# Splitting the second step's outer products between the Pool and Vector engines in the kernel's opening phase

A Trainium2 kernel in raw Bass, reviewed for correctness before it was run.

## The reference

~~~python
import numpy as np
import jax
import jax.numpy as jnp
def _softmax(x, axis=-1):
    return jax.nn.softmax(x, axis=axis)
def _gelu(x):
    return jax.nn.gelu(x, approximate=True)
def _silu(x):
    return jax.nn.silu(x)
def _sigmoid(x):
    return jax.nn.sigmoid(x)
def _layernorm(x, axis=-1, eps=1e-05):
    m = jnp.mean(x, axis=axis, keepdims=True)
    v = jnp.var(x, axis=axis, keepdims=True)
    return (x - m) / jnp.sqrt(v + eps)
def _scatter_add(tgt, idx, src, axis=0):
    return tgt.at[idx].add(src)
def _segment_sum(src, seg, n):
    return jax.ops.segment_sum(src, seg, n)
kernel_name = 'mk_xattn_ffn_d1_seqx_r4_fa3e8d'
def setup_inputs(seed: int=0):
    np.random.seed(seed)
    _w = jnp.asarray
    def _rec_inputs():
        import jax
        import jax.numpy as jnp
        _rk = jax.random.key(seed)
        x = -0.0002928 + 1 * jax.random.normal(jax.random.fold_in(_rk, 1), (8, 256, 512), jnp.float32)
        _lenS = 256 - jax.random.randint(jax.random.fold_in(_rk, 7), (8,), 0, max(1, 256 // 4) + 1, jnp.int32)
        _lenS2 = 256 - jax.random.randint(jax.random.fold_in(_rk, 8), (8,), 0, max(1, 256 // 4) + 1, jnp.int32)
        fside_S2_0 = -0.00337071 + 1.01897 * jax.random.normal(jax.random.fold_in(_rk, 11), (256,), jnp.float32)
        _ctx_2048P = jax.random.normal(jax.random.fold_in(_rk, 12), (8, 16, 512), jnp.float32)
        _ctx_2048c = jax.random.dirichlet(jax.random.fold_in(_rk, 512), 0.3 * jnp.ones((16,), jnp.float32), (8, 256))
        _ctx_2048t = jnp.einsum('bsk,bkd->bsd', _ctx_2048c, _ctx_2048P)
        _ctx_2048t = _ctx_2048t * jax.lax.rsqrt(jnp.mean(jnp.square(_ctx_2048t)) + 1e-12) * 0.953939
        ctx_2048 = 0.000675642 + 1.00031 * (_ctx_2048t + 0.3 * jax.random.normal(jax.random.fold_in(_rk, 612), (8, 256, 512), jnp.float32))
        return (x, fside_S2_0, ctx_2048)
    x, fside_S2_0, ctx_2048 = _rec_inputs()
    def _L0_xattn_setup():
        import jax, jax.numpy as jnp
        import numpy as np
        key = jax.random.key(seed)
        ks = jax.random.split(key, 5)
        B, D, L, NH = (2, 256, 512, 8)
        H = D // NH
        return {'v': jax.random.normal(ks[0], (B, D, L), jnp.float32), 'k': jax.random.normal(ks[1], (H, L), jnp.float32) * 0.1, 'bias': jax.random.normal(ks[2], (D,), jnp.float32), 'x1': jax.random.normal(ks[3], (B, D, L), jnp.float32), 'x2': jax.random.normal(ks[4], (B, D, L), jnp.float32), 'num_heads': NH}
    _L0_xattn_all = _L0_xattn_setup()
    _L0_xattn_in = {k: v for k, v in _L0_xattn_all.items() if k in ('k',)}
    del _L0_xattn_all
    def _L0_ffn_setup():
        import jax, jax.numpy as jnp
        import numpy as np
        HIDDEN = 512
        N_EXPERTS = 8
        N_SHARED = 2
        TOP_K = 2
        MOE_FF = 352
        SHARED_FF = N_SHARED * MOE_FF
        SCALE = 2.5
        BATCH, SEQ = (2, 256)
        key = jax.random.key(seed)
        ks = jax.random.split(key, 8)
        s = 0.02
        return {'hidden_states': jax.random.normal(ks[0], (BATCH, SEQ, HIDDEN), jnp.float32), 'gate_w': jax.random.normal(ks[1], (N_EXPERTS, HIDDEN), jnp.float32) * s, 'shared_wg': jax.random.normal(ks[2], (SHARED_FF, HIDDEN), jnp.float32) * s, 'shared_wu': jax.random.normal(ks[3], (SHARED_FF, HIDDEN), jnp.float32) * s, 'shared_wd': jax.random.normal(ks[4], (HIDDEN, SHARED_FF), jnp.float32) * s, 'exp_wg': jax.random.normal(ks[5], (N_EXPERTS, MOE_FF, HIDDEN), jnp.float32) * s, 'exp_wu': jax.random.normal(ks[6], (N_EXPERTS, MOE_FF, HIDDEN), jnp.float32) * s, 'exp_wd': jax.random.normal(ks[7], (N_EXPERTS, HIDDEN, MOE_FF), jnp.float32) * s}
    _L0_ffn_all = _L0_ffn_setup()
    _L0_ffn_in = {k: v for k, v in _L0_ffn_all.items() if k in ('gate_w', 'shared_wg', 'shared_wu', 'shared_wd', 'exp_wg', 'exp_wu', 'exp_wd')}
    del _L0_ffn_all
    return {'x': x, 'fside_S2_0': fside_S2_0, 'ctx_2048': ctx_2048, 'L0_xattn_k': _L0_xattn_in['k'], 'L0_ffn_gate_w': _L0_ffn_in['gate_w'], 'L0_ffn_shared_wg': _L0_ffn_in['shared_wg'], 'L0_ffn_shared_wu': _L0_ffn_in['shared_wu'], 'L0_ffn_shared_wd': _L0_ffn_in['shared_wd'], 'L0_ffn_exp_wg': _L0_ffn_in['exp_wg'], 'L0_ffn_exp_wu': _L0_ffn_in['exp_wu'], 'L0_ffn_exp_wd': _L0_ffn_in['exp_wd']}
def reference(x, fside_S2_0, ctx_2048, L0_xattn_k, L0_ffn_gate_w, L0_ffn_shared_wg, L0_ffn_shared_wu, L0_ffn_shared_wd, L0_ffn_exp_wg, L0_ffn_exp_wu, L0_ffn_exp_wd):
    import jax
    import jax.numpy as jnp
    def _L0_xattn_ref(v, k, bias, x1, x2, num_heads):
        import jax, jax.numpy as jnp
        import numpy as np
        B, D, L = v.shape
        H = D // num_heads
        fft_size = 2 * L
        vr = v.reshape(B, H, num_heads, L)
        x1r = x1.reshape(B, H, num_heads, L)
        x2r = x2.reshape(B, H, num_heads, L)
        kv = vr[:, :, :, None, :] * x2r[:, :, None, :, :]
        k_f = jnp.fft.rfft(k.astype(jnp.float32), n=fft_size)
        y = jnp.fft.irfft(jnp.fft.rfft(kv, n=fft_size) * k_f[None, :, None, None, :], n=fft_size)[..., :L]
        skip = bias.astype(jnp.float32).reshape(H, num_heads)[None, :, :, None, None]
        y = y + kv * skip
        out = jnp.einsum('bhijl,bhil->bhjl', y, x1r)
        return out.reshape(B, D, L)
    def _L0_ffn_ref(hidden_states, gate_w, shared_wg, shared_wu, shared_wd, exp_wg, exp_wu, exp_wd):
        import jax, jax.numpy as jnp
        import numpy as np
        HIDDEN = 512
        N_EXPERTS = 8
        N_SHARED = 2
        TOP_K = 2
        MOE_FF = 352
        SHARED_FF = N_SHARED * MOE_FF
        SCALE = 2.5
        BATCH, SEQ = (2, 256)
        B, S, D = hidden_states.shape
        T = B * S
        xf = hidden_states.reshape(T, D)
        scores = jax.nn.sigmoid(xf @ gate_w.T)
        topk_w, topk_idx = jax.lax.top_k(scores, TOP_K)
        topk_w = topk_w / (topk_w.sum(axis=-1, keepdims=True) + 1e-20)
        topk_w = topk_w * SCALE
        shared_out = jax.nn.silu(xf @ shared_wg.T) * (xf @ shared_wu.T) @ shared_wd.T
        h = jax.nn.silu(jnp.einsum('td,efd->etf', xf, exp_wg)) * jnp.einsum('td,efd->etf', xf, exp_wu)
        all_out = jnp.einsum('etf,edf->etd', h, exp_wd)
        picked = all_out[topk_idx, jnp.arange(T)[:, None]]
        routed_out = (topk_w[..., None] * picked).sum(axis=1)
        return (shared_out + routed_out).reshape(B, S, D)
    x = x + _L0_xattn_ref(_layernorm(x, axis=-1), L0_xattn_k, fside_S2_0, ctx_2048, ctx_2048, 8)
    x = x + _L0_ffn_ref(_layernorm(x, axis=-1), L0_ffn_gate_w, L0_ffn_shared_wg, L0_ffn_shared_wu, L0_ffn_shared_wd, L0_ffn_exp_wg, L0_ffn_exp_wu, L0_ffn_exp_wd)
    return x
_drawn_inputs = setup_inputs
def setup_inputs(seed=0):
    import zlib
    import numpy as np
    out = dict(_drawn_inputs(seed))
    spreads = {}
    factors = {'L0_ffn_gate_w': 5.244,
     'L0_ffn_shared_wg': 5.792,
     'L0_ffn_shared_wu': 5.672,
     'L0_ffn_shared_wd': 5.672,
     'L0_ffn_exp_wg': 4.618,
     'L0_ffn_exp_wu': 4.499,
     'L0_ffn_exp_wd': 4.514}
    for name, (base, spread) in spreads.items():
        noise = np.random.default_rng([zlib.crc32(name.encode()), seed]).standard_normal(out[name].shape)
        drawn = base * np.exp(spread * noise) if base else spread * noise
        out[name] = jnp.asarray(drawn.astype(out[name].dtype))
    for name, factor in factors.items():
        out[name] = (out[name] * factor).astype(out[name].dtype)
    return out
~~~

## The kernel before

This version passed the check below.

Parts that the change does not touch are left out, as marked.

~~~python
from contextlib import ExitStack
import concourse.bass as bass
from concourse import mybir
ALU = mybir.AluOpType
ACT = mybir.ActivationFunctionType
AX_X = mybir.AxisListType.X
F32 = mybir.dt.float32
F16 = mybir.dt.float16
I32 = mybir.dt.int32
U32 = mybir.dt.uint32
P = 128
B, S, L = 8, 256, 512
NH = 8
H = S // NH
LB = L // P
HG = 8
G = H // HG
RG = HG * NH
TG = B * RG
Q = TG // P
T = B * S
COLS = B * NH * NH
E = 8
FF = 352
FK = -(-FF // P)
SFF = 704
SM = -(-SFF // P)
HALF = SFF % P
SH_GU = LB * 2 * SFF
SH_W = SH_GU + SM * L
SH_PIECE = 1024
SH_PIECES = -(-SH_W // SH_PIECE)
EX_W = 2 * LB * FF + FK * L
EX_PARTS = 4
EX_PIECE = EX_W // EX_PARTS
TILES = 2 * T // P + E - 1
TURNED_LAST = 2
EROWS = T + P
TROWS = E * EROWS + P
ROW_W = 2 * L + 16
SLOT = slice(L, L + 2)
RING = 4
FRONT = 2 * RING
EPS = 1e-5
ROUTE_SCALE = 2.5
WS = 256.0
SLOTS = -(-TILES // RING) * RING
CONST_W = 4 * P + 20 + SLOTS + Q + 1
KREV = L + P
SPLITS = 3
DVE_LOWS = (0, 1, 3, 5, 6, 7, 8, 9, 11) + tuple(range(2 * HG - 2, H, 2))
DOWN_AT = SM
WARM = 20
def xattn_moe(nc, x, ctx, ctx_hidden, skip, krev, gate_w, shared_w, expert_w, consts, table0, zeros, out):
    split_filters = nc.dram_tensor("split_filters", [H, 2 * KREV], F16).ap()
# ... lines 56 to 60 left out
    pair_words = nc.dram_tensor("pair_rows", [TROWS, ROW_W // 2], I32).ap()
    pair_rows = pair_words.bitcast(F16)
    with ExitStack() as stack:
        def sb(name, shape, dt):
            return stack.enter_context(nc.sbuf_tensor(name, shape, dt))
        def sem(name):
            return stack.enter_context(nc.semaphore(name))
        ps = stack.enter_context(nc.psum_tensor("banks", [P, 8, 512], F32))
        arena = sb("arena", [P, E * EX_W], F32)
        place = [0]
        def carve(words):
            place[0] += words
            return arena[:, place[0] - words:place[0]]
        kv = [carve(LB * COLS) for _ in range(2)]
        kvh = [carve(LB * COLS // 2).bitcast(F16) for _ in range(SPLITS)]
        kvl = [carve(LB * COLS // 2).bitcast(F16) for _ in range(SPLITS)]
        prod = carve(LB * COLS)
        vT = [carve(LB * TG) for _ in range(2)]
        cT = [carve(LB * TG) for _ in range(2)]
        filt_raw = carve(L).bitcast(F16)
        filt = [carve(L).bitcast(F16) for _ in range(2)]
# ... lines 82 to 180 left out
        ids = [sb(f"ids{i}", [P, 2], I32) for i in range(RING)]
        xg = [normed[:, i, :].bitcast(F16).rearrange("p (a t) -> p a t", t=P) for i in range(RING)]
        yg = [turned_rows[:, i * L:(i + 1) * L] for i in range(RING)]
        by_token, by_hidden = ([t[:, EX_PIECE + i * FK * P:EX_PIECE + (i + 1) * FK * P].bitcast(F16) for i in range(2)]
                               for t in (x_tok[1].rearrange("p q l -> p (q l)"), mixT))
        whole = (FK - 1) * P
        hm_tail = slice(FK * P - FF + whole, FK * P)
        warm_ready = sem("warm_ready")
        halves_set = sem("halves_set")
        const_in = sem("const_in")
        small_const_in = sem("small_const_in")
        masks_in = sem("masks_in")
        small_in = sem("small_in")
        x_in = [sem(f"x_in{g}") for g in range(G)]
        ctx_in = [sem(f"ctx_in{g}") for g in range(G)]
        cT_in = [sem(f"cT_in{g}") for g in range(G)]
        first_x_in = [sem(f"first_x_in{i}") for i in range(2)]
        first_filt_in = sem("first_filt_in")
        first_filt_high = sem("first_filt_high")
        first_var = sem("first_var")
        first_rstd = sem("first_rstd")
        first_shift = sem("first_shift")
        first_kv = sem("first_kv")
        filt_all_in = sem("filt_all_in")
        filt_split_l = sem("filt_split_l")
        filt_stored = sem("filt_stored")
        filt_in = sem("filt_in")
        filt_ready = sem("filt_ready")
        filt_split_h = sem("filt_split_h")
        shared_in = [sem(f"shared_in{i}") for i in range(SH_PIECES)]
        stage_in = [sem(f"stage_in{i}") for i in range(RING)]
        early_in = {e: [sem(f"early_in{e}{c}") for c in range(EX_PARTS)] for e in early}
        init_done = sem("init_done")
        base_stored = sem("base_stored")
        rows_sent = sem("rows_sent")
        pads_sent = sem("pads_sent")
        slots_moved = sem("slots_moved")
        ids_in = [sem(f"ids_in{i}") for i in range(RING)]
        rows_in = [sem(f"rows_in{i}") for i in range(RING)]
        hidden_in = [sem(f"hidden_in{i}") for i in range(2)]
        added = [sem(f"added{i}") for i in range(2)]
        last_added = sem("last_added")
        kv_ready = sem("kv_ready")
        kvh_ready = sem("kvh_ready")
        kvl_by_dve = sem("kvl_by_dve")
        kvl_by_pool = sem("kvl_by_pool")
        conv_ready = sem("conv_ready")
# ... lines 228 to 278 left out
        GATE, UP = bank[4], bank[5]
# ... lines 280 to 305 left out
        def turn_bank(name, g, k):
            n = sum(len(list(turns_of(*w))) for w in turn_order[:turn_order.index((name, g))])
            return bank[6 + (n + k) % 2]
        first_bank = bank[4:4 + Q]
        turned_bank = bank[5]
        def tile_bank(slot, half):
# ... lines 312 to 314 left out
        def first_rows(half, b2):
            q = slice(2 * half, 2 * half + 2)
            return (x_tok[0][b2 * RG:(b2 + 1) * RG, q, :],
                    x_rows[0].rearrange("(q t) r l -> t r q l", t=2)[b2][:, q, :])
# ... lines 319 to 322 left out
        def low_done(s, n=LB - 1):
# ... lines 324 to 326 left out
            return kvl_by_pool, LB * (s - on_dve) + n + 1
        def by_tile(v, q):
            c = COLS // Q
            return v.rearrange("p (a t) -> p a t", t=COLS)[:, :, q * c:(q + 1) * c]
        def heads(v):
            return v.rearrange("p (a r) -> p a r", r=RG)
        def gate_up_part(t, at, m):
# ... lines 334 to 356 left out
        def _(sp):
# ... lines 358 to 367 left out
            def load_hidden(g):
                sp.dma_start(cT[g % 2], ctx_hidden[g]).then_inc(cT_in[g], 16)
            def store(dst, src, done):
                for b2 in range(2):
# ... lines 372 to 408 left out
            sp.dma_start(con[:, 0:P], consts[:, 0:P]).then_inc(const_in, 16)
            sp.dma_start(cT[0], ctx_hidden[0]).then_inc(cT_in[0], 16)
            sp.dma_start(con[:, P:4 * P], consts[:, P:4 * P]).then_inc(masks_in, 16)
            sp.wait_ge(filt_split_l, 1)
# ... lines 413 to 559 left out
        def _(pool):
            def outer(s, tiles=None):
                g, h = divmod(s, HG)
                v = heads(vT[g % 2])[:, :, h * NH:(h + 1) * NH]
                c = heads(cT[g % 2])[:, :, h * NH:(h + 1) * NH]
                shape = [P, B, NH, NH]
                if s >= 2:
                    pool.wait_ge(*low_done(s - 2))
                for lb in range(LB):
                    a = slice(lb * B, (lb + 1) * B)
                    nc.gpsimd.tensor_tensor(
                        kv[s % 2][:, lb * COLS:(lb + 1) * COLS].rearrange("p (b j i) -> p b j i", i=NH, j=NH),
                        v[:, a, None, :].to_broadcast(shape), c[:, a, :, None].to_broadcast(shape),
                        ALU.mult).then_inc(kv_ready, 1)
            def second_outer(q):
                pool.wait_ge(tokT_done, q + 1)
                pairs_of = B // Q
                to = by_tile(kv[1], q).rearrange("p a (b j i) -> p a b j i", i=NH, j=NH)
                shape = [P, LB, NH, NH]
                for b in range(pairs_of):
                    a = slice(pairs_of * q + b, None, B)
                    v, c = (heads(t)[:, a, NH:2 * NH] for t in (vT[0], cT[0]))
                    last = nc.gpsimd.tensor_tensor(to[:, :, b], v[:, :, None, :].to_broadcast(shape),
                                                   c[:, :, :, None].to_broadcast(shape), ALU.mult)
                last.then_inc(kv_ready, 1)
            def first_inverse_root(half):
                q = slice(2 * half, 2 * half + 2)
                pool.wait_ge(first_var, half + 1)
                nc.gpsimd.tensor_tensor(rstd[:, q], var_eps[:, q], minus_half[:, q], ALU.pow).then_inc(first_rstd, 1)
            def low_parts(s):
                if s not in DVE_LOWS:
                    pool.wait_ge(kvh_ready, s + Q)
                    for lb in range(LB):
                        c = slice(lb * COLS, (lb + 1) * COLS)
                        nc.gpsimd.tensor_tensor(kvl[s % SPLITS][:, c], kv[s % 2][:, c], kvh[s % SPLITS][:, c],
                                                ALU.subtract).then_inc(kvl_by_pool, 1)
            def inverse_root(n):
                pool.wait_ge(var_ready, n)
                nc.gpsimd.tensor_tensor(rstd[:], var_eps[:], minus_half[:], ALU.pow).then_inc(rstd_ready, 1)
            def place(q, k):
                return bass.IndirectOffsetOnAxis(ap=row[:, q, k:k + 1], axis=0)
            def send_rows(g):
                pool.wait_ge(pair_ready, g + 1)
                pool.wait_ge(xf_low, Q * (g + 1))
                pool.wait_ge(slots_moved, g + 2)
                for k in range(2):
                    if k == 1:
                        pool.wait_ge(rows_sent, 16 * Q * (2 * g + 1))
# ... lines 608 to 610 left out
                    for q in range(Q):
                        nc.gpsimd.indirect_dma_start(out=pair_words, out_offset=place(q, k), in_=kept_words[g][:, q],
                                                     in_offset=None).then_inc(rows_sent, 16)
            def piece(i):
                pool.wait_ge(piece_h, i + 1)
                nc.gpsimd.tensor_tensor(shared_piece(i, d_l, gu_l), as_piece(shared_raw(i), i),
                                        shared_piece(i, d_h, gu_h), ALU.subtract).then_inc(shared_l, 1)
            def expert_low(e, c):
                pool.wait_ge(piece_h, high_done(e, c))
                at, raw = e * (2 * EX_W) + c * EX_PIECE, raw_piece(e, c)
                for i in range(2):
                    w = slice(i * EX_PIECE // 2, (i + 1) * EX_PIECE // 2)
                    last = nc.gpsimd.tensor_tensor(experts[:, at + EX_W:at + EX_W + EX_PIECE][:, w], raw[:, w],
                                                   experts[:, at:at + EX_PIECE][:, w], ALU.subtract)
                last.then_inc(piece_l_pool, 1)
            nc.gpsimd.memset(hTl[:, 0, :], 1.0).then_inc(warm_ready, 1)
            nc.gpsimd.memset(minus_half[:], -0.5).then_inc(halves_set, 1)
            nc.gpsimd.memset(stages[:, SH_PIECE:EX_PIECE], 0.0).then_inc(slots_moved, 1)
            nc.gpsimd.memset(normed_rows[:, Q * L:Q * ROW_W // 2], 0.0).then_inc(slots_moved, 1)
            pool.wait_ge(halves_set, 1)
            first_inverse_root(0)
            first_inverse_root(1)
            pool.wait_ge(cT_in[0], 16)
            for q in range(Q):
                second_outer(q)
            pieces_at = {(0, 3): [0], (0, 4): [1], (0, 5): [2], (0, 6): [3], (0, 7): [4], (1, 0): [5], (1, 2): [6],
                         (1, 3): [7], (1, 5): [8]}
            for g in range(G):
                s0 = g * HG
                for h in range(HG):
                    if g != 1 or h != HG - 1:
                        low_parts(s0 + h)
                    if g == 1 and h == HG - 2:
                        low_parts(s0 + h + 1)
                    if h == HG - 2 and g < G - 1:
                        pool.wait_ge(tokT_done, Q * (g + 2))
                        pool.wait_ge(cT_in[g + 1], 16)
                    if s0 + h + 2 < H:
                        outer(s0 + h + 2)
                    if g == 0 and h == 2:
                        inverse_root(1)
                    elif g > 0 and h == 1:
                        inverse_root(2 * g)
                    elif 0 < g < G - 1 and h == (5 if g == 1 else 4):
                        inverse_root(2 * g + 1)
                    for i in pieces_at.get((g, h), ()):
                        piece(i)
# ... lines 658 to 692 left out
        def _(pe):
# ... lines 694 to 748 left out
            def ranks(g):
# ... lines 750 to 752 left out
                for k in range(Q):
                    last = nc.tensor.matmul(t[:, (k + 1) * E:(Q + 1) * E].rearrange("p (q e) -> p q e", e=E), ones16,
                                            picked[:, k:k + 1, :].to_broadcast([P, Q - k, E]), start=False,
                                            stop=(k == Q - 1))
                last.then_inc(rank_ready, 1)
# ... lines 758 to 772 left out
            def down_products(g, q, first=0, end=SM):
                dst, c = down_bank(g, q), slice(q * P, (q + 1) * P)
                for k in range(first, end):
                    w = slice(k * L, (k + 1) * L)
                    nc.tensor.matmul(dst, hTh[:, k, c], d_h[:, w], start=(k == 0), stop=False)
                    if half_tile(k):
# ... lines 779 to 796 left out
            def first_convolve():
                pe.wait_ge(filt_ready, 1)
                for half in range(2):
                    pe.wait_ge(kvl_by_dve, 2 * half + 2)
                    for n in range(LB):
                        c = [slice(m * COLS + half * COLS // 2, m * COLS + (half + 1) * COLS // 2) for m in range(LB)]
                        last = split_products(
                            bank[n][:, c[0]], lambda m: (toeplitz(0, 0, n - m), toeplitz(0, 1, n - m)),
# ... lines 805 to 811 left out
            for q in range(Q):
                pe.wait_ge(v_ready, q + 1)
                transpose_tile(first_bank[q], lambda lb: normed[:, q, lb * P:(lb + 1) * P], tokT_ready)
            first_convolve()
            pe.wait_ge(tokT_done, Q)
# ... lines 817 to 946 left out
                    tile_down(t - 2, t % 2, t // 2, weights_of(t - 2))
            pe.wait_ge(piece_l, low_count(E - 1))
            with pe.Fori(FRONT // RING, (TILES - 3) // RING) as j:
                for u in range(1, RING + 1):
                    t = RING * j + u
                    tile_gate_up(t, u % RING, j + u // RING + 1, weights_of(t))
                    tile_down(t - 2, u % 2, RING // 2 * j + u // 2, weights_of(t - 2))
            for t in range(TILES - TURNED_LAST, TILES):
                tile_gate_up(t, t % RING, t // RING + 1, weights_of(t))
                tile_down(t - 2, t % 2, t // 2, weights_of(t - 2))
                tile_hidden(t)
            for t in range(TILES - TURNED_LAST, TILES):
                tile_down(t, t % 2, None, weights_of(t))
        @block.scalar
        def _(act):
            def turn_filter(s):
                act.wait_ge(filt_in, 16 * s)
                if s >= 2:
                    act.wait_ge(conv_ready, LB * (s - 1))
                nc.scalar.activation(filt[s % 2].rearrange("p (t l) -> p t l", t=2), backward(filt_raw, 2), ACT.Copy
                                     ).then_inc(filt_ready, 1)
            def high_parts(s):
                act.wait_ge(kv_ready, LB * s)
                if s >= SPLITS:
                    act.wait_ge(conv_ready, LB * (s - SPLITS + 1))
                nc.scalar.activation(kvh[s % SPLITS], kv[s % 2], ACT.Copy).then_inc(kvh_ready, 1)
            def first_filter_high():
                act.wait_ge(first_filt_in, 16)
                nc.scalar.activation(filt[0][:, 0:L].rearrange("p (t l) -> p t l", t=1),
                                     backward(filt_raw.bitcast(F32), 1), ACT.Copy, scale=WS).then_inc(first_filt_high, 1)
            def first_turned(q):
                act.wait_ge(tokT_ready, q + 1)
                nc.scalar.copy(vT[0].rearrange("p (a t) -> p a t", a=LB)[:, :, q * P:(q + 1) * P],
                               first_bank[q].rearrange("p (a t) -> p a t", a=LB)).then_inc(tokT_done, 1)
            def first_high_parts(q):
                act.wait_ge(first_kv, q + 1)
                nc.scalar.activation(by_tile(kvh[0], q), by_tile(kv[0], q), ACT.Copy).then_inc(kvh_ready, 1)
            def next_parts(s):
                if s < H:
                    turn_filter(s)
                if s + 1 < H:
                    high_parts(s + 1)
            def layer_norm(src, done, tiles=range(Q)):
                for q in tiles:
                    nc.scalar.activation(normed[:, q, :], src[:, q, :], ACT.Identity, bias=shift[:, q:q + 1],
                                         scale=rstd[:, q:q + 1]).then_inc(done, 1)
            def values(g):
# ... lines 994 to 1027 left out
            def gated_silu(g, m, gate=GATE):
                act.wait_ge(gu_ready, SM * g + m + 1)
                p = slice(0, HALF if half_tile(m) else P)
                if g == 0 and m in (1, 2):
                    act.wait_ge(skipsum_ready, Q + 2 * m)
                nc.scalar.activation(silu[p, :], gate[p, :], ACT.Silu, scale=1 / WS).then_inc(silu_ready, 1)
            def gated_high(g, m):
                p = slice(0, HALF if half_tile(m) else P)
                act.wait_ge(hm_done, SM * g + m + 2)
                if g > 0:
# ... lines 1038 to 1061 left out
                nc.scalar.activation(raw, raw, ACT.Copy, scale=WS).then_inc(piece_h, 1)
            def shared(i):
                act.wait_ge(shared_in[i], 16 * shared_loads(i))
                raw = shared_raw(i)
                nc.scalar.activation(shared_piece(i, d_h, gu_h), as_piece(raw, i), ACT.Copy, scale=WS)
                nc.scalar.activation(raw, raw, ACT.Copy, scale=WS).then_inc(piece_h, 1)
            for half in range(2):
                act.dma_start(*first_rows(half, 1)).then_inc(first_x_in[half], 16)
            act.dma_start(filt_raw.bitcast(F32), first_filter).then_inc(first_filt_in, 16)
            act.dma_start(con[:, 4 * P:CONST_W], consts[:, 4 * P:CONST_W]).then_inc(small_const_in, 16)
            act.wait_ge(filt_all_in, 16)
            nc.scalar.activation(filt_split[:, 0:KREV], filt_all, ACT.Copy, scale=WS).then_inc(filt_split_h, 1)
            nc.scalar.activation(filt_all, filt_all, ACT.Copy, scale=WS).then_inc(filt_split_h, 1)
            act.wait_ge(first_shift, 1)
            layer_norm(x_tok[0], v_ready, range(0, 2))
            first_filter_high()
            first_high_parts(0)
            act.wait_ge(first_shift, 2)
            layer_norm(x_tok[0], v_ready, range(2, 3))
            first_high_parts(1)
            layer_norm(x_tok[0], v_ready, range(3, Q))
            first_turned(0)
            first_turned(1)
            for q in range(2, Q):
                first_high_parts(q)
                first_turned(q)
            high_parts(1)
            next_parts(1)
            act.wait_ge(small_in, 32)
            nc.scalar.activation(gate_h[:], gate_raw[:], ACT.Copy, scale=WS).then_inc(gate_split_h, 1)
            shared_at = {(0, 3): [0], (0, 4): [1], (0, 5): [2], (0, 6): [3], (0, 7): [4], (0, 8): [5], (1, 1): [6]}
            for g in range(G):
                s0 = g * HG
                for h in range(1, HG + 1):
                    if g == G - 1 and h == HG - 1:
                        break
                    if g == 1 and h == 2:
                        turn_filter(s0 + h + 1)
                        shared(7)
                        high_parts(s0 + h + 2)
                        shared(8)
                        load_sigmoid(0)
                        continue
                    for i in shared_at.get((g, h), ()):
                        shared(i)
                    if g == 0 and 5 <= h <= 6:
                        turned(1, range(2 * h - 10, 2 * h - 8))
                    elif g == 1 and h == 3:
                        scores(0)
# ... lines 1111 to 1233 left out
        def _(dve):
# ... lines 1235 to 1244 left out
            def first_moments(half):
                tiles, q2 = range(2 * half, 2 * half + 2), slice(2 * half, 2 * half + 2)
                dve.wait_ge(first_x_in[half], 32)
                link(*[nc.vector.bn_stats(stats[:, q, :], x_tok[0][:, q, :]) for q in tiles])
                link(*[nc.vector.bn_aggr(meanvar[:, q, :], stats[:, q, :]) for q in tiles])
                nc.vector.tensor_scalar(var_eps[:, q2], meanvar[:, q2, 1], EPS, None, ALU.add).then_inc(first_var, 1)
            def first_shift_by(half):
                q = slice(2 * half, 2 * half + 2)
                dve.wait_ge(first_rstd, half + 1)
                nc.vector.scalar_tensor_tensor(out=shift[:, q], in0=meanvar[:, q, 0], scalar=-1.0, in1=rstd[:, q],
                                               op0=ALU.mult, op1=ALU.mult).then_inc(first_shift, 1)
            def first_filter_low():
                dve.wait_ge(first_filt_high, 1)
                one = "p (t l) -> p t l"
                nc.vector.scalar_tensor_tensor(out=filt[0][:, L:2 * L].rearrange(one, t=1),
                                               in0=backward(filt_raw.bitcast(F32), 1), scalar=WS,
                                               in1=filt[0][:, 0:L].rearrange(one, t=1), op0=ALU.mult, op1=ALU.subtract
                                               ).then_inc(filt_ready, 1)
            def first_outer(q):
                dve.wait_ge(tokT_ready, q + 1)
                dve.wait_ge(cT_in[0], 16)
                pairs_of = B // Q
                v = first_bank[q].rearrange("p (a b r) -> p a b r", a=LB, b=pairs_of)[:, :, :, 0:NH]
                c = heads(cT[0])[:, :, 0:NH]
                to = by_tile(kv[0], q).rearrange("p a (b j i) -> p a b j i", i=NH, j=NH)
                shape = [P, LB, NH, NH]
                for b in range(pairs_of):
                    a = slice(pairs_of * q + b, None, B)
                    last = nc.vector.tensor_tensor(to[:, :, b], v[:, :, b, None, :].to_broadcast(shape),
                                                   c[:, a, :, None].to_broadcast(shape), ALU.mult)
                last.then_inc(first_kv, 1)
            def first_low(q):
                dve.wait_ge(kvh_ready, q + 1)
                nc.vector.tensor_tensor(by_tile(kvl[0], q), by_tile(kv[0], q), by_tile(kvh[0], q), ALU.subtract
                                        ).then_inc(kvl_by_dve, 1)
            def low_parts(s):
                if s in DVE_LOWS:
                    dve.wait_ge(kvh_ready, s + Q)
                    nc.vector.tensor_tensor(kvl[s % SPLITS], kv[s % 2], kvh[s % SPLITS], ALU.subtract
                                            ).then_inc(kvl_by_dve, 1)
            def finish(s, h, g):
                products(s, h, g)
                total(s, h)
            def products(s, h, g, blocks=range(LB)):
                if s > 0:
                    dve.wait_ge(mix_done, s)
                for n in blocks:
                    dve.wait_ge(conv_ready, LB * s + n + 1)
                    c = heads(cT[g % 2])[:, n * B:(n + 1) * B, h * NH:(h + 1) * NH]
                    nc.vector.tensor_tensor(
                        prod[:, n * COLS:(n + 1) * COLS].rearrange("p (b j i) -> p b j i", i=NH, j=NH),
                        bank[n].rearrange("p (b j i) -> p b j i", i=NH, j=NH),
                        c[:, :, None, :].to_broadcast([P, B, NH, NH]), ALU.mult).then_inc(prod_done, 1)
            def total(s, h):
                dve.wait_ge(prod_done, LB * s + LB)
                nc.vector.tensor_reduce(heads(mixT)[:, :, h * NH:(h + 1) * NH],
                                        prod.rearrange("p (a j i) -> p a j i", i=NH, j=NH), AX_X, ALU.add
                                        ).then_inc(mix_done, 1)
            def tile_moments(src, tiles):
# ... lines 1304 to 1337 left out
            def pick(g):
# ... lines 1339 to 1341 left out
                link(nc.vector.tensor_copy(topf[:], topi[:, :, 0:2]))
                shape = [P, Q, 2, E]
                for k in range(2):
                    shape = [P, Q, E]
                    i = nc.vector.tensor_tensor(onehot[:, :, k, :], iota8[:, None, :].to_broadcast(shape),
                                                topf[:, :, k:k + 1].to_broadcast(shape), ALU.is_equal)
                    link(i)
                nc.vector.tensor_tensor(picked[:, 0:Q, :], onehot[:, :, 0, :], onehot[:, :, 1, :], ALU.add
# ... lines 1350 to 1353 left out
            def pair_places(g):
# ... lines 1355 to 1358 left out
                link(nc.vector.tensor_tensor(rank[:], t[:, 0:Q * E].rearrange("p (q e) -> p q e", e=E),
                                             next_row[:, None, :].to_broadcast([P, Q, E]), ALU.add))
                nc.vector.tensor_tensor(next_row[:], next_row[:], t[:, Q * E:(Q + 1) * E], ALU.add
                                        ).then_inc(rank_used, 1)
# ... lines 1363 to 1370 left out
            def pair_weights(g):
                link(nc.vector.tensor_scalar(wsum[:], wsum[:], 1e-20, None, ALU.add))
                link(nc.vector.reciprocal(winv[:], wsum[:]))
                link(nc.vector.tensor_tensor(wtop[:], top[:, :, 0:2], winv[:, :, None].to_broadcast([P, Q, 2]), ALU.mult))
                slots = (first_slot[g], second_slot[:])
                link(*[nc.vector.tensor_scalar(slots[k][:, :, 1], wtop[:, :, k], ROUTE_SCALE / WS, None, ALU.mult)
                       for k in range(2)], nc.vector.tensor_copy(slots[0][:, :, 0].bitcast(I32), tok_ids[:]))
                nc.vector.tensor_copy(slots[1][:, :, 0].bitcast(I32), tok_ids[:]).then_inc(pair_ready, 1)
            def tile_counts():
# ... lines 1380 to 1385 left out
                link(nc.vector.scalar_tensor_tensor(out=t_no[:], in0=tile_no, scalar=float(-TILES),
                                                    in1=n_end[:, E - 1:E].to_broadcast([1, SLOTS]), op0=ALU.add, op1=ALU.add))
                shape = [1, SLOTS, E]
                link(nc.vector.tensor_tensor(past[:], t_no[:, :, None].to_broadcast(shape),
                                             n_end[:, None, :].to_broadcast(shape), ALU.is_ge),
                     nc.vector.tensor_scalar(t_empty[:], t_no[:], 0.0, float(E * EROWS), ALU.is_lt, ALU.mult),
                     nc.vector.tensor_scalar(tile_prev[:], tile_no, 1.0, None, ALU.add))
            def tile_rows():
                shape = [1, SLOTS, E]
                link(nc.vector.tensor_tensor(past_n[:], past[:], n_f[:, None, :].to_broadcast(shape), ALU.mult),
                     nc.vector.tensor_reduce(t_exp[:], past[:], AX_X, ALU.add),
                     nc.vector.tensor_tensor(t_no[:], t_no[:], t_empty[:], ALU.add),
# ... lines 1398 to 1402 left out
                link(nc.vector.tensor_tensor(t_row[:], t_row[:], t_start, ALU.subtract),
                     nc.vector.tensor_scalar(tile_w[:], t_exp[:], float(E - 1), float(2 * EX_W), ALU.min, ALU.mult),
                     nc.vector.tensor_scalar(tile_need[:], t_exp[:], 2.0, float(E - 1), ALU.max, ALU.min))
                follows = slice(1, SLOTS)
                link(nc.vector.tensor_scalar(tile_need[:], tile_need[:], float(EX_PARTS),
                                             float(low_count(pool_expert) - pool_expert * EX_PARTS), ALU.mult, ALU.add),
# ... lines 1409 to 1422 left out
            def gated_product(g, m, up=UP):
                dve.wait_ge(silu_ready, SM * g + m + 1)
                if not isinstance(m, int) or SM * g + m > 0:
                    dve.wait_ge(hl_ready, SM * g + m)
                p = slice(0, HALF if half_tile(m) else P)
                if half_tile(m):
                    up = GATE[HALF:2 * HALF, :]
                nc.vector.scalar_tensor_tensor(out=hm[p, :], in0=up, scalar=1 / WS, in1=silu[p, :], op0=ALU.mult,
                                               op1=ALU.mult).then_inc(hm_done, 1)
            def gated_low(g, m):
                dve.wait_ge(hh_ready, SM * g + m + 1)
                p = slice(0, HALF if half_tile(m) else P)
                one = "p o t -> p (o t)"
                low = hTh[HALF:2 * HALF, 0:1, :] if half_tile(m) else hTl[p, bass.ds(m, 1), :]
# ... lines 1437 to 1463 left out
                shift_by(shift_ready)
            def expert_piece(e, c):
                at = e * (2 * EX_W) + c * EX_PIECE
                dve.wait_ge(piece_h, high_done(e, c))
                nc.vector.scalar_tensor_tensor(
                    out=experts[:, bass.ds(at + EX_W, EX_PIECE)], in0=raw_piece(e, c), scalar=WS,
                    in1=experts[:, bass.ds(at, EX_PIECE)], op0=ALU.mult, op1=ALU.subtract).then_inc(piece_l, 1)
            def expert(e, *parts):
                for c in parts or range(EX_PARTS):
                    expert_piece(e, c)
            first_moments(0)
            filter_low()
            first_shift_by(0)
            first_moments(1)
            first_outer(0)
            first_shift_by(1)
            first_outer(1)
            first_filter_low()
            first_low(0)
            first_low(1)
            first_outer(2)
            first_outer(3)
            first_low(2)
            first_low(3)
            dve.wait_ge(small_const_in, 16)
            dve.wait_ge(masks_in, 16)
            nc.vector.tensor_copy(next_row[:], first_row).then_inc(hm_done, 1)
            nc.vector.tensor_copy(masks16[:], con[:, 2 * P:4 * P])
            nc.vector.tensor_scalar(picked[:, Q, :], iota8, 0.0, None, ALU.mult)
            skip_product(0, 0)
            skip_product(0, 1)
            products(0, 0, 0, range(0, LB - 1))
            low_parts(1)
            products(0, 0, 0, range(LB - 1, LB))
            total(0, 0)
            skip_term(0, 0)
            skip_product(0, 2)
            skip_term(0, 1)
            skip_product(0, 3)
            for h in range(1, HG):
                low_parts(h + 1)
                finish(h, h, 0)
                if h == 1:
                    value_moments(1)
                elif h == 2:
                    values(1)
                    skip_term(0, 2)
                    skip_term(0, 3)
                elif h == 3:
                    dve.wait_ge(gate_split_h, 1)
                    nc.vector.scalar_tensor_tensor(out=gate_l[:], in0=gate_raw[:], scalar=WS, in1=gate_h[:],
                                                   op0=ALU.mult, op1=ALU.subtract).then_inc(gate_split_l, 1)
            for g in range(1, G):
                s0 = g * HG
                if g == 1:
                    products(s0, 0, g, range(0, LB - 1))
                    low_parts(s0 + 1)
                    products(s0, 0, g, range(LB - 1, LB))
                    mixed_tile(0, 0)
                    mixed_tile(0, 1)
# ... lines 1524 to 1528 left out
                    mixed_moments(0, True)
                    products(s0 + 1, 1, g, range(0, 1))
                elif g == 2:
                    low_parts(s0 + 1)
                    products(s0, 0, g)
                    mixed(g - 1)
                    add_shared(g - 2, 0)
                    total(s0, 0)
                    add_shared(g - 2, 1)
                else:
                    low_parts(s0 + 1)
                    products(s0, 0, g)
                    mixed_tile(g - 1, 0)
                    mixed_tile(g - 1, 1)
# ... lines 1543 to 1556 left out
                if g == 1:
                    products(s0 + 1, 1, g, range(1, LB))
                    feed_low(0, range(0, 1))
                    total(s0 + 1, 1)
                    feed_low(0, range(1, 3))
                    products(s0 + 2, 2, g, range(0, 1))
                    low_parts(s0 + 3)
                    feed_low(0, range(3, Q))
                    products(s0 + 2, 2, g, range(1, LB))
                    total(s0 + 2, 2)
                else:
# ... lines 1568 to 1571 left out
                if g == 1:
                    products(s0 + 3, 3, g, range(0, LB - 1))
                gated(g - 1, 0)
                if g == 1:
                    products(s0 + 3, 3, g, range(LB - 1, LB))
                    total(s0 + 3, 3)
                    skip_product(1, 0)
# ... lines 1579 to 1674 left out
            def tile_turned_low(t, slot):
                dve.wait_ge(r_hh, t + 1)
                nc.vector.tensor_tensor(by_hidden[slot][:, FK * P:2 * FK * P], turned_bank[:, 0:FK * P],
                                        by_hidden[slot][:, 0:FK * P], ALU.subtract).then_inc(r_hl, 1)
            nc.vector.tensor_scalar(hm[:, whole:FK * P - FF + whole], iota8[:, 0:1].to_broadcast([P, FK * P - FF]),
                                    0.0, None, ALU.mult)
            tile_gated(0, 0)
# ... lines 1682 to 1697 left out
def constants():
# ... lines 1699 to 1701 left out
    con[:, 0:P] = np.eye(P)
    con[:, P:2 * P] = p[:, None] // NH == p[None, :] // NH
    con[:, 2 * P:3 * P] = p[:, None] < p[None, :]
    con[:, 3 * P:4 * P] = 1
# ... lines 1706 to 1715 left out
def kernel(x, fside_S2_0, ctx_2048, L0_xattn_k, L0_ffn_gate_w, L0_ffn_shared_wg, L0_ffn_shared_wu, L0_ffn_shared_wd,
# ... lines 1717 to 1720 left out
    def rows(w, n):
        w = w.reshape(*w.shape[:-2], n, P, w.shape[-1])
        w = np.moveaxis(w, -3, -2)
        return w.reshape(*w.shape[:-2], n * w.shape[-1])
    def padded(w, n):
        return np.concatenate([w, np.zeros((*w.shape[:-1], n - w.shape[-1]), w.dtype)], -1)
    a = {k: np.asarray(v) for k, v in dict(
        x=x, skip=fside_S2_0, ctx=ctx_2048, k=L0_xattn_k, gate=L0_ffn_gate_w, sg=L0_ffn_shared_wg, su=L0_ffn_shared_wu,
# ... lines 1729 to 1738 left out
    arrays = {
        "x": a["x"], "ctx": a["ctx"],
        "ctx_hidden": a["ctx"].reshape(B, G, RG, LB, P).transpose(1, 4, 3, 0, 2).reshape(G, P, LB * TG),
        "skip": np.tile(a["skip"].reshape(G, RG).T, (2, 1)),
# ... lines 1743 to 1750 left out
    args = [nc.dram_tensor(k, v.shape, mybir.dt.from_np(v.dtype), kind="ExternalInput").ap() for k, v in arrays.items()]
    out = nc.dram_tensor("out", (T + P, L), F32, kind="ExternalOutput").ap()
# ... lines 1753 to 1756 left out
~~~

## The change

The opening of the kernel is bound by the Pool engine, which forms all four token tiles of the step-1 outer product from the transposed copy `vT[0]`. The change leaves tiles 0 and 1 on Pool and gives tiles 2 and 3 to the Vector engine, which reads the transposed values straight from PSUM in `first_bank[q]`. A new semaphore, `second_kv`, holds the Scalar engine's copies of those two banks and its rounding of `kv[1]` until the Vector products are done. Pool's two remaining tiles raise `kv_ready` by `Q // 2` each, so later counts keep their values.

~~~diff
--- before.py
+++ after.py
@@ -200,8 +200,9 @@
         first_var = sem("first_var")
         first_rstd = sem("first_rstd")
         first_shift = sem("first_shift")
         first_kv = sem("first_kv")
+        second_kv = sem("second_kv")
         filt_all_in = sem("filt_all_in")
         filt_split_l = sem("filt_split_l")
         filt_stored = sem("filt_stored")
         filt_in = sem("filt_in")
@@ -580,9 +581,9 @@
                     a = slice(pairs_of * q + b, None, B)
                     v, c = (heads(t)[:, a, NH:2 * NH] for t in (vT[0], cT[0]))
                     last = nc.gpsimd.tensor_tensor(to[:, :, b], v[:, :, None, :].to_broadcast(shape),
                                                    c[:, :, :, None].to_broadcast(shape), ALU.mult)
-                last.then_inc(kv_ready, 1)
+                last.then_inc(kv_ready, Q // 2)
             def first_inverse_root(half):
                 q = slice(2 * half, 2 * half + 2)
                 pool.wait_ge(first_var, half + 1)
                 nc.gpsimd.tensor_tensor(rstd[:, q], var_eps[:, q], minus_half[:, q], ALU.pow).then_inc(first_rstd, 1)
@@ -630,9 +631,9 @@
             pool.wait_ge(halves_set, 1)
             first_inverse_root(0)
             first_inverse_root(1)
             pool.wait_ge(cT_in[0], 16)
-            for q in range(Q):
+            for q in range(2):
                 second_outer(q)
             pieces_at = {(0, 3): [0], (0, 4): [1], (0, 5): [2], (0, 6): [3], (0, 7): [4], (1, 0): [5], (1, 2): [6],
                          (1, 3): [7], (1, 5): [8]}
             for g in range(G):
@@ -966,8 +967,10 @@
                 nc.scalar.activation(filt[s % 2].rearrange("p (t l) -> p t l", t=2), backward(filt_raw, 2), ACT.Copy
                                      ).then_inc(filt_ready, 1)
             def high_parts(s):
                 act.wait_ge(kv_ready, LB * s)
+                if s == 1:
+                    act.wait_ge(second_kv, 2)
                 if s >= SPLITS:
                     act.wait_ge(conv_ready, LB * (s - SPLITS + 1))
                 nc.scalar.activation(kvh[s % SPLITS], kv[s % 2], ACT.Copy).then_inc(kvh_ready, 1)
             def first_filter_high():
@@ -1081,11 +1084,14 @@
             first_high_parts(1)
             layer_norm(x_tok[0], v_ready, range(3, Q))
             first_turned(0)
             first_turned(1)
-            for q in range(2, Q):
-                first_high_parts(q)
-                first_turned(q)
+            first_high_parts(2)
+            first_high_parts(3)
+            act.wait_ge(second_kv, 1)
+            first_turned(2)
+            act.wait_ge(second_kv, 2)
+            first_turned(3)
             high_parts(1)
             next_parts(1)
             act.wait_ge(small_in, 32)
             nc.scalar.activation(gate_h[:], gate_raw[:], ACT.Copy, scale=WS).then_inc(gate_split_h, 1)
@@ -1272,8 +1278,19 @@
                     a = slice(pairs_of * q + b, None, B)
                     last = nc.vector.tensor_tensor(to[:, :, b], v[:, :, b, None, :].to_broadcast(shape),
                                                    c[:, a, :, None].to_broadcast(shape), ALU.mult)
                 last.then_inc(first_kv, 1)
+            def second_outer(q):
+                pairs_of = B // Q
+                v = first_bank[q].rearrange("p (a b r) -> p a b r", a=LB, b=pairs_of)[:, :, :, NH:2 * NH]
+                c = heads(cT[0])[:, :, NH:2 * NH]
+                to = by_tile(kv[1], q).rearrange("p a (b j i) -> p a b j i", i=NH, j=NH)
+                shape = [P, LB, NH, NH]
+                for b in range(pairs_of):
+                    a = slice(pairs_of * q + b, None, B)
+                    last = nc.vector.tensor_tensor(to[:, :, b], v[:, :, b, None, :].to_broadcast(shape),
+                                                   c[:, a, :, None].to_broadcast(shape), ALU.mult)
+                last.then_inc(second_kv, 1)
             def first_low(q):
                 dve.wait_ge(kvh_ready, q + 1)
                 nc.vector.tensor_tensor(by_tile(kvl[0], q), by_tile(kv[0], q), by_tile(kvh[0], q), ALU.subtract
                                         ).then_inc(kvl_by_dve, 1)
@@ -1483,19 +1500,20 @@
             first_low(1)
             first_outer(2)
             first_outer(3)
             first_low(2)
+            second_outer(2)
             first_low(3)
+            second_outer(3)
             dve.wait_ge(small_const_in, 16)
             dve.wait_ge(masks_in, 16)
             nc.vector.tensor_copy(next_row[:], first_row).then_inc(hm_done, 1)
             nc.vector.tensor_copy(masks16[:], con[:, 2 * P:4 * P])
             nc.vector.tensor_scalar(picked[:, Q, :], iota8, 0.0, None, ALU.mult)
             skip_product(0, 0)
             skip_product(0, 1)
-            products(0, 0, 0, range(0, LB - 1))
             low_parts(1)
-            products(0, 0, 0, range(LB - 1, LB))
+            products(0, 0, 0)
             total(0, 0)
             skip_term(0, 0)
             skip_product(0, 2)
             skip_term(0, 1)
~~~

## The check

The check is the build for the chip, then a run in the instruction-level simulator with its race detector on. The run must end, and the outputs must be finite and agree with the reference within bounds. The ways it can end:

A. it passes
B. a data race: two accesses to the same memory (SBUF, PSUM or DRAM) that nothing orders, a PSUM bank conflict among them
C. a semaphore race: a wait that different increments can meet, or an increment or clear that is not ordered with a wait and can change what the wait sees
D. deadlock or hang: instructions wait on each other for ever, whether the build finds the cycle, the simulator stops, or the run times out
E. NaN or inf turns up in an output or on the way
F. wrong values: finite, but they differ from the reference by more than the check allows
G. a read of memory that was never written or still holds another tile's data, or an access out of bounds
H. the build refuses the kernel: no space, an operand or instruction that the hardware rules do not allow, or a check of the builder such as low-precision accumulation
I. the chip stops the program with an error

## The review, before the run

Sizes: Q = 4, LB = 4, COLS = 512, B = 8 and `pairs_of` = 2, so tile q holds batches 2q and 2q+1.

**`kv_ready` counts.** Pool raises it by 2 twice, giving 4 = LB·1 for `high_parts(1)`. Each later `outer` adds 4, so `LB * s` still holds. An increment of 2 on a compute instruction is unusual. The Trainium skill's overview lists compute increments as 1, so a small build risk remains.

**`second_kv`.** Only Vector raises it, to 1 and then 2. Scalar waits for 1, 2 and 2. Safe.

**`kv[1]`.** Pool writes column slices 0 and 1, Vector writes 2 and 3; `by_tile` keeps them disjoint. `high_parts(1)` waits for both engines. `low_parts(1)` waits for `kvh_ready` 5. `outer(3)` rewrites `kv[1]` only after `low_done(1)`. Safe.

**PSUM banks 6 and 7.** The Trainium skill's PSUM page says two engines reading one bank and quadrant collide. `first_turned(2)` now follows `second_kv` 1 and `first_turned(3)` follows `second_kv` 2, so Vector has left each bank. PE reuses the banks after `pe.wait_ge(tokT_done, Q)`, which follows both. Safe.

**Deadlock.** Scalar runs `first_high_parts(2)` and `first_high_parts(3)` before its first `second_kv` wait, and these need only `first_kv` 3 and 4. Vector's `first_low(2)` and `first_low(3)` need only those. There is no cycle. `products(0, 0, 0)` behind `low_parts(1)` adds none.

**Indices.** The Vector `second_outer` is `first_outer` with `NH:2 * NH` and `kv[1]`, so layout and dtype match.

**`vT[0]`, the doubtful place.** Scalar's `first_turned(q)` writes tile q. Pool's `second_outer` reads it, and so does every `outer(s)` with s from 2 to 7.

- Before the change, Pool ran `second_outer(3)`, which contains `pool.wait_ge(tokT_done, q + 1)` with value 4. That also ordered the following `outer(2)` after all four copies.
- Now `for q in range(2)` stops at `tokT_done` 2. The loop then reaches g = 0, h = 0. `low_parts(0)` does nothing on Pool, because 0 is in `DVE_LOWS`, and `outer(2)` follows.
- `outer(2)` takes `v = heads(vT[g % 2])[:, :, h * NH:(h + 1) * NH]` over all 32 (lb, batch) groups, so it includes batches 4 to 7 from tiles 2 and 3.
- Its only wait is `pool.wait_ge(*low_done(s - 2))`. The body of `low_done` is partly left out. Four `first_low` increments complete step 0, so `low_done(0)` should be `kvl_by_dve` 4, reached at `first_low(3)`.
- `first_low(3)` follows `kvh_ready` 4, from `first_high_parts(3)`. Scalar's new order puts `first_turned(2)` and `first_turned(3)` after that instruction. On Vector, `second_outer(3)` comes after `first_low(3)`, and `first_turned(3)` waits for it.

No chain therefore leads from `first_turned(2)` or `first_turned(3)` to `outer(2)`. The wait `pool.wait_ge(tokT_done, Q * (g + 2))` comes only at h = 6 and is too late. `outer(3)` is covered, because `low_done(1)` passes through `high_parts(1)`, which follows `first_turned(3)` on Scalar.

Timing does not hide it. Pool should finish its two tiles near the time `first_low(3)` ends. At that moment Vector still has two 256-element multiplies in `second_outer(3)`, and only then does Scalar start a 512-column copy of tile 3. Pool can read batches 6 and 7 before they are written. In that order the bytes are unwritten arena, so G could be reported first. The read is also unordered with the `first_turned(2)` write, which probably lands just before it, so the race detector has a pair at that same instruction.

A Pool wait for `tokT_done` ≥ Q before `outer(2)` would close this.

Least trusted place: Pool's `outer(2)` reading `vT[0]` with only `tokT_done` 2 behind it.

Chances: A 6%, B 75%, C 2%, D 2%, E 6%, F 1%, G 4%, H 3%, I 1%.

Forecast: B.

## The result

The version read memory that it had not written, or went out of bounds.

~~~text
RuntimeError: Attempt to read data for sbuf tensor arena (id: 6) accessed memory that's partially uninitialized
~~~

## The repair

A later version passed the same check. Against the failing version:

~~~diff
--- before.py
+++ after.py
@@ -628,18 +628,19 @@
             nc.gpsimd.memset(minus_half[:], -0.5).then_inc(halves_set, 1)
             nc.gpsimd.memset(stages[:, SH_PIECE:EX_PIECE], 0.0).then_inc(slots_moved, 1)
             nc.gpsimd.memset(normed_rows[:, Q * L:Q * ROW_W // 2], 0.0).then_inc(slots_moved, 1)
             pool.wait_ge(halves_set, 1)
             first_inverse_root(0)
             first_inverse_root(1)
             pool.wait_ge(cT_in[0], 16)
             for q in range(2):
                 second_outer(q)
+            pool.wait_ge(tokT_done, Q)
             pieces_at = {(0, 3): [0], (0, 4): [1], (0, 5): [2], (0, 6): [3], (0, 7): [4], (1, 0): [5], (1, 2): [6],
                          (1, 3): [7], (1, 5): [8]}
             for g in range(G):
                 s0 = g * HG
                 for h in range(HG):
                     if g != 1 or h != HG - 1:
                         low_parts(s0 + h)
                     if g == 1 and h == HG - 2:
                         low_parts(s0 + h + 1)
~~~

## Why

**The fault.** The change shortens Pool's opening loop from `for q in range(Q):` to `for q in range(2):`. Each `second_outer(q)` on Pool begins with `pool.wait_ge(tokT_done, q + 1)`. With Q = 4 the old loop ended behind `tokT_done` 4, so everything Pool did afterwards came after all four `first_turned` copies into `vT[0]`. The new loop ends behind `tokT_done` 2.

Pool's next instruction that reads `vT[0]` is in `outer(2)`. At g = 0, h = 0, `low_parts(0)` emits nothing on Pool because 0 is in `DVE_LOWS`. Then `if s0 + h + 2 < H: outer(s0 + h + 2)` runs.

`outer(2)` reads `heads(vT[g % 2])` over eight groups for each `lb`, one group per batch. `first_turned(q)` fills columns `q * P:(q + 1) * P` of the 512 in each block. That is two batches, because RG = 64 and P = 128. Batches 4 to 7 therefore come from `first_turned(2)` and `first_turned(3)`.

The only wait inside `outer(2)` is `pool.wait_ge(*low_done(s - 2))`, that is `low_done(0)`. The branch of `low_done` for steps done on Vector is left out. `first_convolve` waits for `kvl_by_dve` 2 and then 4, so the natural value here is `kvl_by_dve` 4, reached at `first_low(3)`.

On Vector, `first_low(3)` stands before `second_outer(3)`. On Scalar, `act.wait_ge(second_kv, 2)` stands before `first_turned(3)`. Pool can thus be released while Vector still has `second_outer(3)` to run, and Scalar copies tile 3 only after that.

On this path Pool reads `vT[0]`, which is carved from `arena`, with the columns of batches 0 to 3 written and at least those of batches 6 and 7 not yet written. This fits the message: a read of `arena` that is "partially uninitialized".

Before the change Scalar ran `first_turned(q)` without waiting for Vector's step-1 products. Pool's own wait for count 4 also closed the gap. The change moved the copies of tiles 2 and 3 later and dropped that wait at the same time.

**The repair.** Its single line, `pool.wait_ge(tokT_done, Q)`, stands after the shortened loop and before any `outer`. `tokT_done` reaches 4 only when the four `first_turned` copies have completed. Pool runs its stream in order, so the line covers `outer(2)` and every later read of group 0.

It restores the lost ordering, so it cures the fault and does not only quiet the check. It is also the whole difference between the failing version and the passing one.

It adds no cycle. Scalar's four copies need PE's transposes, Vector's `second_outer(2)` and `second_outer(3)`, and earlier work. `high_parts(1)` needs `kv_ready` 4, which Pool's two `second_outer` calls raise before the new wait. The first `kv_ready` wait in `high_parts` that needs `outer(2)` is `high_parts(2)`, for 8.

The rest of the change stays as it was and passes: the increments of `Q // 2`, the `second_kv` semaphore, Vector's `second_outer`, and the merged `products(0, 0, 0)`.

**Not settled.** The message names `arena` but neither the instruction nor the columns. Whether tile 2 was also missing at the read is not shown. Whether the race detector would have reported the same pair had the copy landed first is also not shown.

## On a chip

Yes: nothing would order Pool's read of `vT[0]` after Scalar's copies, so if Pool came first, step 2's products for the late batches would be formed from whatever those bytes held, and the output could be wrong with no error. This rests on the code and on the Trainium skill's architecture overview, which says that the engines run independently and that unsynchronised access to the same memory is a real hazard; no chip run is shown.

## The review in hindsight

The review named the cause, the unordered instruction and the repair, but chose B with 75% and gave G 4%. The deciding step was right: it asked what else `pool.wait_ge(tokT_done, q + 1)` had been ordering, and found that `outer(2)` still reads batches 4 to 7.

The letter went wrong after the review had worked out that Pool could read ahead of the tile 3 copy. The review said "Pool can read batches 6 and 7 before they are written. In that order the bytes are unwritten arena". It then gave weight to "which probably lands just before it, so the race detector has a pair at that same instruction". That assumed the tile 2 copy had already landed, and that the race report would come ahead of the check on unwritten bytes. Neither was checked.

Its own timing had Vector still multiplying in `second_outer(3)` while Scalar's tile 3 copy waited on `second_kv`. The visible code shows no writer of those `vT[0]` columns before the `first_turned` calls. An early read of a buffer in its first use meets unwritten bytes at the read itself, which points to G.

## What to carry to other kernels

When iterations of a loop move to another engine, list the waits inside the removed iterations and ask which later instructions of the old engine relied on them. Here the wait for the last tile also guarded the next read across all batches, and the repair put it back as a wait of its own. When the missing order concerns a buffer's first fill and timing puts the read ahead of the write, a report of unwritten memory from the simulator can be the first failure, even though the cause is a missing wait.
